# A change to a kernel

A Trainium2 kernel in raw Bass. Each change is traced through the code before it is run; then its result is given, and at the end why.

## The inputs

From the reference program:

~~~python
kernel_name = 'mk_macaron_d2_jaxref_r8_693ff9'
~~~

The reference program's inputs, by name, type and shape:

~~~text
L0_attn_hidden_states: float32 [4, 1024, 128]
L0_attn_in_proj_w: float32 [512, 128]
L0_attn_out_proj_w: float32 [128, 256]
L0_attn_conv_w_f: float32 [256, 4]
L0_attn_conv_b_f: float32 [256]
L0_attn_x_proj_w_f: float32 [40, 256]
L0_attn_dt_proj_w_f: float32 [256, 8]
L0_attn_dt_proj_b_f: float32 [256]
L0_attn_A_log_f: float32 [256, 16]
L0_attn_D_f: float32 [256]
L0_attn_conv_w_r: float32 [256, 4]
L0_attn_conv_b_r: float32 [256]
L0_attn_x_proj_w_r: float32 [40, 256]
L0_attn_dt_proj_w_r: float32 [256, 8]
L0_attn_dt_proj_b_r: float32 [256]
L0_attn_A_log_r: float32 [256, 16]
L0_attn_D_r: float32 [256]
L0_ffn_Wr1: float32 [128, 32]
L0_ffn_br1: float32 [32]
L0_ffn_Wr2: float32 [32, 8]
L0_ffn_br2: float32 [8]
L0_ffn_Ws1: float32 [128, 512]
L0_ffn_bs1: float32 [512]
L0_ffn_Ws2: float32 [512, 128]
L0_ffn_bs2: float32 [128]
L0_ffn_We1: float32 [8, 128, 512]
L0_ffn_be1: float32 [8, 512]
L0_ffn_We2: float32 [8, 512, 128]
L0_ffn_be2: float32 [8, 128]
L1_attn_w_in: float32 [384, 128]
L1_attn_b_in: float32 [384]
L1_attn_w_out: float32 [128, 128]
L1_attn_b_out: float32 [128]
L1_ffn_w1_w: float32 [512, 128]
L1_ffn_w1_s: float32 [512]
L1_ffn_w2_w: float32 [512, 128]
L1_ffn_w2_s: float32 [512]
L1_ffn_h1_w: float32 [512, 512]
L1_ffn_h1_s: float32 [512]
L1_ffn_h2_w: float32 [512, 512]
L1_ffn_h2_s: float32 [512]
L1_ffn_w3_w: float32 [128, 512]
L1_ffn_w3_s: float32 [128]
~~~

## The kernel

This version passes the check below. Parts that the changes do not touch are left out, as marked.

~~~python
from contextlib import ExitStack
import numpy as np
import concourse.bass as bass
from concourse import mybir
F32 = mybir.dt.float32
F32R = mybir.dt.float32r
ACT = mybir.ActivationFunctionType
ALU = mybir.AluOpType
AX = mybir.AxisListType.X
P = 128
NBATCH, SEQ = 4, 1024
TOKENS = NBATCH * SEQ
TILES = TOKENS // P
BLK = 512
NBLK = TOKENS // BLK
TPB = BLK // P
EPS = 1e-5
def wait(eng, sem, value):
    if not isinstance(value, int) or value > 0:
        eng.wait_ge(sem, value)
class Chain:
    def __init__(self, eng, sem, base=0):
        self.eng, self.sem, self.base, self.n = eng, sem, base, 0
# ... lines 24 to 29 left out
class Phase:
    def __init__(self, nc, ctx, tag):
        self.nc, self.ctx, self.tag, self.sems = nc, ctx, tag, []
    def sb(self, name, shape, dt=F32):
        return self.ctx.enter_context(self.nc.sbuf_tensor(f"{self.tag}_{name}", shape, dt))
    def ps(self, name, shape, dt=F32):
        return self.ctx.enter_context(self.nc.psum_tensor(f"{self.tag}_{name}", shape, dt))
    def sem(self, name):
        s = self.ctx.enter_context(self.nc.semaphore(f"{self.tag}_{name}"))
        self.sems.append(s)
        return s
# ... lines 41 to 43 left out
        last = [n for n in nums if n + 1 not in nums]
# ... lines 45 to 52 left out
        last = dve.bn_stats(stats[:, t, :], x_tile(t))
# ... lines 54 to 57 left out
        last = dve.bn_aggr(mv[:, t, :], stats[:, t, :])
    return last
class Returned:
# ... lines 61 to 83 left out
    def add(self, dve, ring, s_weighed, s_read, x, b, ch):
# ... lines 85 to 107 left out
def moe_ffn(nc, tag, x, ident, w, rows, tail, loads=None):
    E = 8
    KC = 4
# ... lines 111 to 121 left out
    with ExitStack() as ctx:
        ph = Phase(nc, ctx, tag)
        sb, sem = ph.sb, ph.sem
# ... lines 125 to 133 left out
        NWG, NXG, NYT, NXN, NOB, NOA = 4, 3, 3, 4, 8, 5
# ... lines 135 to 160 left out
        tot, cum, exc, dst = (sb(n, [P, E, TILES]) for n in ("tot", "cum", "exc", "dst"))
# ... lines 162 to 169 left out
        U = ph.ps("U", [P, 4, BLK])
        Y = ph.ps("Y", [P, 2, BLK])
        R = ph.ps("R", [P, BLK])
        T = ph.ps("T", [P, BLK])
        s_wr, s_ws, s_consts = sem("wr"), sem("ws"), sem("consts")
        s_wg, s_xg = rows["wg"], rows["xg"]
        s_st = [sem(f"st{i}") for i in range(NYT)]
        s_xst = [sem(f"xst{i}") for i in range(NXN)]
        s_cst, s_gch = sem("cst"), sem("gch")
        s_pre = sem("pre")
# ... lines 180 to 184 left out
        s_M, s_pos, s_dst, s_ej = sem("M"), sem("pos"), sem("dst"), sem("ej")
# ... lines 186 to 204 left out
        GROUPS = {(1, 2): (0, 1), (1, 3): (1, 3), (2, 0): (3, 4), (2, 1): (4, 5), (2, 2): (5, 6), (2, 3): (6, 8),
# ... lines 206 to 210 left out
        with nc.Block() as block:
            @block.sync
            def _(sp):
# ... lines 214 to 221 left out
                for j in range(JOBS):
                    sp.wait_ge(s_yo, SH + j + 1)
                    sp.dma_start(tail.orows[j * BLK:(j + 1) * BLK].rearrange("(t p) c -> p t c", p=P),
                                 yt[:, j % NYT, :].rearrange("p (t c) -> p t c", t=TPB))\
                      .then_inc(s_st[j % NYT], 16)
                for j in range(JOBS - NYT, JOBS):
                    sp.wait_ge(s_st[j % NYT], 16 * (j // NYT + 1))
            @block.tensor
            def _(pe):
                def norm_T(b):
# ... lines 232 to 234 left out
                    for t in range(TPB):
                        c = slice(t * P, (t + 1) * P)
                        mm = pe.transpose(U[:, b % 2, c], xn[:, b % NXN, c], ident[:])
                    mm.then_inc(s_xT, 1)
# ... lines 239 to 246 left out
                def logits(b):
                    pe.wait_ge(s_r1, b + 1)
                    for t in range(TPB):
                        at = (b * TPB + t) * E
                        mm = pe.matmul(T[:, at:at + E], r1[:, b % 2, t * P:(t + 1) * P], wr[:, P:P + E],
                                       start=True, stop=True)
                    mm.then_inc(s_lg, 1)
# ... lines 254 to 278 left out
                def down(u):
# ... lines 280 to 286 left out
                    for k in range(KC):
# ... lines 288 to 291 left out
                        mm = pe.matmul(Y[:, q, :], w2h[:, v, c], hl[:, q, k, :], start=False, stop=(k == KC - 1))
                    mm.then_inc(s_dn, 1)
                def out_T(u):
                    pe.wait_ge(s_ye, u + 1)
                    wait(pe, s_yo, u)
                    for t in range(TPB):
                        c = slice(t * P, (t + 1) * P)
                        mm = pe.transpose(R[:, c], ysb[:, u % 2, c], ident[:])
                    mm.then_inc(s_yT, 1)
                def rows_T(j):
# ... lines 302 to 307 left out
                    for t in range(TPB):
                        c = slice(t * P, (t + 1) * P)
                        mm = pe.transpose(T[:, c], xg[:, j % NXG, c], ident[:])
                    mm.then_inc(s_xT, 1)
# ... lines 312 to 324 left out
                pe.wait_ge(s_pre, 2)
# ... lines 326 to 347 left out
            def _(act):
                def split_x(b):
                    act.wait_ge(s_xT, b + 1)
                    act.activation(xh[:, b, :], U[:, b % 2, :], ACT.Copy).then_inc(s_xh, 1)
# ... lines 352 to 356 left out
                def rows_high(u):
                    act.wait_ge(s_xT, u + 1)
                    act.activation(xh[:, u % SH, :], T[:], ACT.Copy).then_inc(s_xh, 1)
# ... lines 360 to 375 left out
                for b in range(SH + 1):
# ... lines 377 to 380 left out
                    if b == 1:
                        act.wait_ge(s_ws, 16)
                        act.activation(w1h[:, 2, :], wg[:, SHARED, 0:BLK], ACT.Copy).then_inc(s_wsh, 1)
                    if b == 2:
                        act.activation(w2h[:, 2, :], wg[:, SHARED, BLK:2 * BLK], ACT.Copy).then_inc(s_wsh, 1)
# ... lines 386 to 393 left out
            def _(dve):
# ... lines 395 to 480 left out
                def experts():
# ... lines 482 to 485 left out
                    dve.tensor_scalar(widx[:], ejc[:], C["part"], None, ALU.add).then_inc(s_ej, 1)
# ... lines 487 to 517 left out
                def take(u):
                    dve.wait_ge(s_yT, u + 1)
                    if u < SH:
                        xb = x[:, u * BLK:(u + 1) * BLK]
                        dve.scalar_tensor_tensor(xb, R[:], 0.5, xb, ALU.mult, ALU.add).then_inc(s_yo, 1)
                    else:
                        j = u - SH
                        if j >= NYT:
                            dve.wait_ge(s_st[j % NYT], 16 * (j // NYT))
# ... lines 527 to 548 left out
                dve.tensor_tensor(wr1l[:], wr[:, 0:P], wr1h[:].bitcast(F32), ALU.subtract).then_inc(s_pre, 2)
# ... lines 550 to 593 left out
            def _(pool):
                def rstd_of(b):
                    at = slice(b * TPB, (b + 1) * TPB)
                    pool.wait_ge(s_mv, b + 1)
                    pool.tensor_tensor(veps[:, at], mv[:, at, 1], eps[:], ALU.add).then_inc(s_ve, 1)
# ... lines 599 to 619 left out
                pool.memset(root_e[:], float(np.exp(0.5))).then_inc(s_cst, 1)
# ... lines 621 to 639 left out
def ternary_ffn(nc, tag, x, ident, w, stores=None, back=None):
    KC = 4
# ... lines 642 to 644 left out
    with ExitStack() as ctx:
        ph = Phase(nc, ctx, tag)
        sb, sem = ph.sb, ph.sem
        NW = 2 + KC + KC + 1
# ... lines 649 to 661 left out
        U = ph.ps("U", [P, 4, BLK])
        Y = ph.ps("Y", [P, 2, BLK])
        T = ph.ps("T", [P, 2, BLK])
# ... lines 665 to 704 left out
        with nc.Block() as block:
# ... lines 706 to 716 left out
            def _(pe):
# ... lines 718 to 722 left out
                def stage(i, s, a, first=False, after=None):
# ... lines 724 to 726 left out
                    for k in range(KC):
# ... lines 728 to 735 left out
                        else:
# ... lines 737 to 739 left out
                            for c in range(KC):
# ... lines 741 to 743 left out
                                mm = passes(U[:, n % 4, :], 2 + KC * (s - 1) + c, k, a, hh[:, a, src, c, :],
                                            hl[:, a, src, c, :], c == 0, c == KC - 1)
                            mm.then_inc(s_up, 1)
                def output(i, a):
                    wait(pe, s_yc, 2 * (i - 1) + a + 1)
                    for c in range(KC):
                        pe.wait_ge(s_hl, i * NHID + hid(2, a, c) + 1)
                        mm = passes(Y[:, a, :], NW - 1, c, a, hh[:, a, 0, c, :], hl[:, a, 0, c, :],
                                    c == 0, c == KC - 1)
                    mm.then_inc(s_y, 1)
                def norm_T(i, a):
                    pe.wait_ge(s_xn, 2 * i + a + 1)
                    wait(pe, s_x, 2 * (i - 1))
                    for t in range(TPB):
                        mm = pe.transpose(T[:, a, t * P:(t + 1) * P], xn[:, a, t, :], ident[:])
                    mm.then_inc(s_xT, 1)
                def sum_T(i, a):
                    pe.wait_ge(s_yc, 2 * i + a + 1)
                    pe.wait_ge(s_xl, 2 * (i + 1) + a + 1)
                    for t in range(TPB):
                        mm = pe.transpose(T[:, a, t * P:(t + 1) * P], outT[:, a, t * P:(t + 1) * P], ident[:])
                    mm.then_inc(s_aT, 1)
# ... lines 766 to 789 left out
            def _(act):
                def split_x(i, a):
                    act.wait_ge(s_xT, 2 * i + a + 1)
                    wait(act, s_up, (i - 1) * NPROD + first_prod[0, a] + 2 * KC)
                    act.activation(xh[:, a, :], T[:, a, :], ACT.Copy).then_inc(s_xh, 1)
                def high(i, a, k):
                    act.wait_ge(s_ud, i * DVE_READS + KC * a + k + 1)
                    act.activation(hh[:, a, 0, k, :], hf[:, k, :], ACT.Copy).then_inc(s_hh, 1)
                def split(n):
                    act.wait_ge(s_wst[n % 4], 16 * (n // 4 + 1))
                    act.activation(wh[:, n, :], wst[:, n % 4, :], ACT.Copy).then_inc(s_wsc, 1)
# ... lines 801 to 847 left out
            def _(dve):
# ... lines 849 to 868 left out
                def stage(i, s, a, first=False, ch=None):
                    for k in range(KC):
                        h = hid(s, a, k)
                        if s == 0:
# ... lines 873 to 876 left out
                            dve.scalar_tensor_tensor(hf[:, k, :], U[:, (n + 1) % 4, :],
                                                     scal[:, KC + k:KC + k + 1], raw[:, k, :],
                                                     ALU.mult, ALU.mult).then_inc(s_ud, 1)
# ... lines 880 to 905 left out
                def update(i, a):
                    dve.wait_ge(s_aT, 2 * i + a + 1)
                    xb = x[:, bass.ds((2 * i + a) * BLK, BLK)]
                    dve.scalar_tensor_tensor(xb, T[:, a, :], 0.5, xb, ALU.mult, ALU.add).then_inc(s_x, 1)
# ... lines 910 to 953 left out
            def _(pool):
                def rstd_of(i, a):
                    b = 2 * i + a
                    pool.wait_ge(s_mv, b + 1)
                    pool.tensor_tensor(veps[:, a], mv[:, a, :, 1], eps[:], ALU.add).then_inc(s_ve, 1)
# ... lines 959 to 968 left out
                head, rest = range(TPB), range(TPB, 2 * TPB)
# ... lines 970 to 985 left out
def mamba(nc, tag, x, ident, w, back):
    NS = 16
    DBC = 2 * 2 * NS
    DBL = DBC + 8
    HALF = 2
# ... lines 991 to 993 left out
    TAPS = 4
# ... lines 995 to 1044 left out
    with ExitStack() as ctx:
        ph = Phase(nc, ctx, tag)
        sb, sem = ph.sb, ph.sem
# ... lines 1048 to 1075 left out
        diag = sb("diag", [P, 2, HALF, P])
        ring = sb("ring", [P, 4, 2 * BLK])
        Y = ph.ps("Y", [P, HALF, BLK])
        BX = ph.ps("BX", [P, 2 + BRING, BLK])
        O = ph.ps("O", [P, BLK])
        crow = nc.dram_tensor(f"{tag}_crow", (4, NS, BLK), F32, kind="Internal").ap()
        s_ldw, s_ld, s_sel = sem("ldw"), sem("ld"), sem("sel")
        s_cst, s_aexp, s_wh, s_wc, s_wl, s_pre = (sem(n) for n in ("cst", "aexp", "wh", "wc", "wl", "pre"))
# ... lines 1084 to 1086 left out
        s_pad, s_xn, s_xh = sem("pad"), sem("xn"), sem("xh")
# ... lines 1088 to 1099 left out
        GROUPS = (slice(0, TPB), slice(TPB, TPS)) + tuple(slice(i * TPS, (i + 1) * TPS) for i in range(1, NBATCH))
# ... lines 1101 to 1103 left out
        LOADS = ((vecs[:], w["vecs"]), (xpw[:], w["x_proj"]), (dtw[:], w["dt_proj"]), (alog[:], w["A_log"]),
# ... lines 1105 to 1124 left out
        def chunk(c):
            return slice(c * BLK, (c + 1) * BLK)
        def padded(c, shift=0):
            return slice(PADW + c * BLK + shift, PADW + (c + 1) * BLK + shift)
        with nc.Block() as block:
            @block.sync
            def _(sp):
                sp.dma_start(wi[:], w["in_proj"]).then_inc(s_ldw, 16)
                sp.dma_start(taps, w["conv_rows"]).then_inc(s_ldw, 16)
                for dst, src in LOADS:
                    sp.dma_start(dst, src).then_inc(s_ld, 16)
# ... lines 1136 to 1143 left out
            def _(pe):
# ... lines 1145 to 1157 left out
                def o_use(b, v, use):
# ... lines 1159 to 1162 left out
                    if kind == "T":
                        pe.wait_ge(s_xn, 2 * i + c + 1)
                        for t in range(TPB):
                            mm = pe.transpose(O[:, t * P:(t + 1) * P], xn[:, t, :], ident[:])
                    elif kind == "x":
                        f = slice(part * P, (part + 1) * P)
                        for s in range(TAPS):
# ... lines 1170 to 1173 left out
                            mm = pe.matmul(O[:], wch[:, e, k, f], xl[:, at], start=False, stop=s == TAPS - 1)
                    elif kind == "z":
# ... lines 1176 to 1178 left out
                        mm = pe.matmul(O[:], wzh[:, f], xl[:, padded(c)], start=False, stop=True)
                    elif kind == "xp":
# ... lines 1181 to 1184 left out
                        for h in range(HALF):
                            mm = pe.matmul(O[0:DBL, :], xpw[:, e, h, :], xs[:, tb % 4, h, :],
                                           start=h == 0, stop=h == 1)
                    elif kind == "dt":
                        pe.wait_ge(s_dbl, tb + 1)
                        mm = pe.matmul(O[:], dtw[:, e, part, :], dbl[:, tb % 2, :], start=True, stop=True)
                    else:
                        pe.wait_ge(s_g, 4 * i + (2 if c else 4))
                        for t in range(TPB):
                            for h in range(HALF):
                                mm = pe.matmul(O[:, t * P:(t + 1) * P], ys[:, h, c, t * P:(t + 1) * P],
                                               wo[:, h, :], start=h == 0, stop=h == 1)
                    mm.then_inc(s_O, 1)
# ... lines 1198 to 1219 left out
                for b in range(-1, NB + 1):
# ... lines 1221 to 1223 left out
                    if b == 0:
                        pe.wait_ge(s_pre, 3)
                        rows(0, 0)
                        rows(0, 1)
                    for v in range(NS):
                        if (b, v) == (-1, 1):
                            pe.wait_ge(s_wl, 2)
                        if (b, v) == (-1, 5):
                            pe.wait_ge(s_ld, 16 * len(LOADS))
# ... lines 1233 to 1241 left out
            def _(act):
                nc.scalar.preload_act_table_set("silu_and_others")
                act.wait_ge(s_cst, 4)
                act.activation(xh[:, 0:PADW], pads[:], ACT.Copy).then_inc(s_pad, 1)
                act.activation(xl[:, 0:PADW], pads[:], ACT.Copy).then_inc(s_pad, 1)
                act.activation(xh[:, PADW + SEQ:], pads[:], ACT.Copy).then_inc(s_pad, 1)
                act.activation(xl[:, PADW + SEQ:], pads[:], ACT.Copy).then_inc(s_pad, 1)
                act.wait_ge(s_ldw, 32)
                act.activation(wzh[:], wi[:, 256:512], ACT.Copy).then_inc(s_wh, 1)
# ... lines 1251 to 1259 left out
                act.activation(wcv[0], taps, ACT.Copy).then_inc(s_wh, 1)
# ... lines 1261 to 1263 left out
                act.wait_ge(s_ld, 16 * len(LOADS))
                def o_read(b, v, use):
# ... lines 1266 to 1270 left out
                    if kind == "T":
                        act.activation(xh[:, padded(c)], O[:], ACT.Copy).then_inc(s_xh, 1)
# ... lines 1273 to 1279 left out
                    elif kind == "x":
                        act.activation(xs[:, tb % 4, part, :], O[:], ACT.Copy).then_inc(s_Oa, 1)
                    elif kind == "z":
                        wait(act, s_g, 4 * i)
                        act.activation(zs[:, part, c, :], O[:], ACT.Copy).then_inc(s_Oa, 1)
                    elif kind == "xp":
                        wait(act, s_crow, 16 * tb)
                        act.activation(dbl[:, tb % 2, :], O[0:DBL, :], ACT.Copy).then_inc(s_dbl, 1)
                        act.activation(bcs[0:DBC, tb % 4, :], O[0:DBC, :], ACT.Copy).then_inc(s_Oa, 1)
# ... lines 1289 to 1336 left out
                def drain_y(b):
                    _, _, c = place(b)
                    act.wait_ge(s_y, UB * (b + 1))
                    for h in range(HALF):
                        act.activation(ys[:, h, c, :], Y[:, h, :], ACT.Copy).then_inc(s_ye, 1)
                for b in range(-1, NB + 1):
                    uses, silu = uses_of(b), silus_of(b)
                    if b == 0:
                        act.wait_ge(s_pre, 3)
# ... lines 1346 to 1371 left out
            def _(dve):
# ... lines 1373 to 1384 left out
                def gate(b):
# ... lines 1386 to 1388 left out
                    for h in range(HALF):
                        dve.tensor_tensor(ys[:, h, c, :], zs[:, h, c, :], Y[:, h, :], ALU.mult).then_inc(s_g, 1)
                def product(G):
                    return BX[:, row_bank(G // 2) if G % 2 else half_bank(G // 2), :]
                def scan(G):
# ... lines 1394 to 1407 left out
                    dve.tensor_tensor_scan(out, a, bb, init, ALU.mult, ALU.add).then_inc(s_scan, 1)
# ... lines 1409 to 1417 left out
                for b in range(-1, NB + 1):
                    uses = uses_of(b)
                    for v in range(NS):
                        if has_scan(b):
# ... lines 1422 to 1429 left out
                            dve.tensor_tensor(both_banks(Q), u[:, b % 2, :, :],
                                              BX[:, row_bank(Q), :].unsqueeze(1).broadcast_to([P, HALF, BLK]),
                                              ALU.mult).then_inc(s_bx, 2)
# ... lines 1433 to 1451 left out
                        if slot_of(b, 2, "out")(v):
# ... lines 1453 to 1455 left out
                            dve.tensor_tensor(xb, xb, O[:], ALU.add).then_inc(s_Od, 1)
                        if b < 0:
                            if slot_of(b, 3, "dt")(v):
                                _, part, _ = uses[v - 3]
                                dve.wait_ge(s_ln, part + 1)
                                dve.tensor_tensor(rl[:, part, :], rl[:, part, :], ln[:], ALU.add).then_inc(s_sr, 1)
# ... lines 1462 to 1471 left out
                            if slot_of(b, 6, "dt")(v):
                                _, part, _ = uses[v - 6]
                                dve.wait_ge(s_dt, part + 1)
                                dve.tensor_tensor(u[:, 0, part, :], dt[:, 0, part, :], xs[:, 0, part, :],
                                                  ALU.mult).then_inc(s_u, 1)
                        if (b, v) == (-1, 3):
                            returned(1)
                            statistics(GROUPS[1])
                            dve.wait_ge(s_ld, 16 * len(LOADS))
# ... lines 1481 to 1484 left out
                            last.then_inc(s_pre, 1)
                            dve.wait_ge(s_sel, 16)
                            dve.tensor_copy(sel[0:DBC], sels).then_inc(s_pre, 1)
                            dve.wait_ge(s_cst, 5)
                            zeros = H[DBC:P, :, 0:BLK]
                            dve.tensor_scalar(sel[DBC:P].rearrange("p (a n) c -> p a (n c)", a=RING), zeros,
                                              0.0, None, ALU.mult).then_inc(s_rest, 1)
                            dve.tensor_scalar(bcs[DBC:P], zeros, 0.0, None, ALU.mult).then_inc(s_rest, 1)
                            dve.wait_ge(s_aexp, 1)
                            dve.tensor_scalar(aneg[:], aneg[:], -1.0, None, ALU.mult).then_inc(s_pre, 1)
            @block.gpsimd
            def _(pool):
# ... lines 1497 to 1501 left out
                def root(n):
                    t = GROUPS[n]
                    pool.wait_ge(s_mv, n + 1)
                    pool.tensor_scalar(veps[:, t], mv[:, t, 1], EPS, None, ALU.add).then_inc(s_ve, 1)
# ... lines 1506 to 1508 left out
                    pool.tensor_tensor(mv[:, t, 1], mv[:, t, 0], rstd[:, t], ALU.mult).then_inc(s_ve, 1)
                    pool.wait_ge(s_ve, 3 * n + 3)
                    pool.tensor_scalar(mv[:, t, 1], mv[:, t, 1], -1.0, None, ALU.mult).then_inc(s_rstd, 1)
# ... lines 1512 to 1521 left out
                for b in range(-1, NB):
                    uses = uses_of(b)
                    for v in range(NS):
# ... lines 1525 to 1528 left out
                        if has_scan(b):
                            for h in range(HALF):
# ... lines 1531 to 1535 left out
                                pool.tensor_tensor(hc[:, G % HCRING, :], H[:, s, span], cb[:, v % RING, :],
                                                   ALU.mult).then_inc(s_hc, 1)
# ... lines 1538 to 1545 left out
                        if slot_of(b, 6, "dt")(v):
                            _, part, tb = uses[v - 6]
                            pool.wait_ge(s_dt, 2 * tb + part + 1)
                            pool.tensor_tensor(u[:, tb % 2, part, :], dt[:, tb % 2, part, :], xs[:, tb % 4, part, :],
                                               ALU.mult).then_inc(s_u, 1)
# ... lines 1551 to 1560 left out
                        if slot_of(b, 3, "dt")(v):
                            _, part, tb = uses[v - 3]
                            pool.wait_ge(s_ln, 2 * tb + part + 1)
                            pool.tensor_tensor(rl[:, part, :], rl[:, part, :], ln[:], ALU.add).then_inc(s_sr, 1)
        ph.clear()
def attention(nc, tag, x, ident, w):
# ... lines 1567 to 1572 stand in the diff
    PR = 2 * GH
    SU = [(t, c, j) for t, c in ((3, 0), (2, 0), (0, 0), (1, 0), (4, 0), (5, 0), (5, 1), (6, 0), (4, 1), (6, 1),
                                 (7, 0), (7, 1)) for j in range(GH)]
    STEPS = [(c, kt) for c in range(NCH) for kt in range(TPB * (c + 1))]
    NS, NT = len(SU), len(STEPS)
    SPS = NS // NT
    DIAG = [v for v, (c, kt) in enumerate(STEPS) if kt >= TPB * c]
    def slot_uses(stage, g):
        if stage == "tail":
# ... lines 1582 to 1584 left out
        if stage == "pre":
            uses.update({-7: ("xT", 0, 0, 0), -6: ("xT", 0, 0, 1), -5: ("K", 0, 0, 0), -4: ("K", 0, 0, 1),
# ... lines 1587 to 1593 left out
        if stage != "last" or g + 2 < GROUPS:
            rel, n = (g + 2) // GROUPS, (g + 2) % GROUPS
            uses.update({0: ("K", rel, n, 0), 2: ("K", rel, n, 1), 4: ("Q", rel, n, 0), 5: ("Q", rel, n, 1),
# ... lines 1597 to 1599 left out
        if stage in ("mid", "last"):
# ... lines 1601 to 1604 left out
        if stage in ("first", "mid") and g == 1:
# ... lines 1606 to 1612 left out
    def total(w, stage, keep=lambda g, v: True):
# ... lines 1614 to 1626 left out
        last = SLOTS[prev][-1]
        return base(w, stage, i) - total(w, prev, lambda gg, vv: gg == last and vv > v)
    def steps(stage):
        return range(-7, NT) if stage == "pre" else range(9) if stage == "tail" else range(NT)
    def use_before(stage, g, v, back):
        v -= back
        if v < 0 and stage != "pre":
# ... lines 1634 to 1638 left out
    def has_exp(stage):
        return stage not in ("pre", "tail")
    def has_max(stage, g):
        return stage != "tail" and not (stage == "last" and g + 1 == GROUPS)
    def all_slots(slot):
        slot("pre", 0, -1)
# ... lines 1645 to 1651 left out
        slot("tail", NBATCH, 0)
    with ExitStack() as ctx:
        ph = Phase(nc, ctx, tag)
        sb, sem = ph.sb, ph.sem
        NW = 2 * GROUPS
        wst = sb("wst", [P, NW, P])
        wh, wl = sb("wh", [P, NW, P], F32R), sb("wl", [P, NW, P], F32R)
        wvs = sb("wvs", [P, GROUPS * GH * VW])
        wvh, wvl = sb("wvh", [P, GROUPS * GH * VW], F32R), sb("wvl", [P, GROUPS * GH * VW], F32R)
        vb = sb("vb", [P, GROUPS * GH * VW])
# ... lines 1662 to 1670 stand in the diff
        veps, rstd = sb("veps", [P, TILES]), sb("rstd", [P, TILES])
# ... lines 1672 to 1678 stand in the diff
        pt = sb("pt", [P, PR, BLK])
        ov = sb("ov", [P, NCH, BLK])
        rs = sb("rs", [P, TPB, GH])
        on = sb("on", [P, TPS, P])
        oT = sb("oT", [P, NCH, BLK])
        att, pos = sb("att", [P, BLK]), sb("pos", [P, BLK])
        W = ph.ps("W", [P, 6, BLK])
        PV = ph.ps("PV", [P, BLK])
        M = ph.ps("M", [P, BLK])
        s_ld, s_cst, s_wh, s_pre = sem("ld"), sem("cst"), sem("wh"), sem("pre")
        s_bsc = sem("bsc")
        s_mv, s_ve, s_rstd = sem("mv"), sem("ve"), sem("rstd")
# ... lines 1691 to 1704 stand in the diff
            return W[:, v + 5, :] if early(v) else M[:]
        def chunk(c):
            return slice(c * BLK, (c + 1) * BLK)
        def tile(t):
            return slice(t * P, (t + 1) * P)
        def head(j):
            return slice(ROWS * j, ROWS * (j + 1))
        with nc.Block() as block:
            @block.sync
            def _(sp):
                for dst, src in LOADS:
                    sp.dma_start(dst, src).then_inc(s_ld, 16)
            @block.tensor
            def _(pe):
                def passes(out, ah, al, bh, bl):
                    pe.matmul(out, ah, bh, start=True, stop=False)
                    pe.matmul(out, al, bh, start=False, stop=False)
                    return pe.matmul(out, ah, bl, start=False, stop=True)
                def max_unit(G, g, s):
# ... lines 1724 to 1737 stand in the diff
                    if kt == 0 and j == 0:
                        pe.wait_ge(s_Md, through("D", stage, i, g, 1) if c else through("D", stage, i, g - 1, 7))
# ... lines 1740 to 1747 stand in the diff
                    r = max(0, kt - TPB * c)
                    if kt == 0:
                        wait(pe, s_ov, 2 * G + c)
                    for j in range(GH):
# ... lines 1752 to 1757 left out
                        pe.matmul(PV[head(j), r * P:], V[:, kt, g * GH + j, :], pt[:, u % PR, 0:BLK - r * P],
                                  start=kt == 0, stop=kt == TPB * (c + 1) - 1).then_inc(s_pv, 1)
                def m_use(stage, i, g, v, use):
                    kind, rel, n, c = use
                    G = (i + rel) * GROUPS + n
                    if early(v):
                        if kind == "K" and c == 0:
                            pe.wait_ge(s_Md, through("D", stage, i, g, v - 1))
                        k = n if kind == "Q" else GROUPS + n
                        passes(out_bank(v), wh[:, k, :], wl[:, k, :], xh[:, chunk(c)], xl[:, chunk(c)])\
# ... lines 1768 to 1772 left out
                    if kind in ("max", "norm", "xT", "oT"):
# ... lines 1774 to 1784 left out
                        for t in range(TPB):
                            mm = pe.transpose(M[:, tile(t)], src[t], ident[:])
                    elif kind in ("Q", "K"):
                        k = n if kind == "Q" else GROUPS + n
                        mm = passes(M[:], wh[:, k, :], wl[:, k, :], xh[:, chunk(c)], xl[:, chunk(c)])
                    elif kind == "V":
                        f = slice(n * GV, (n + 1) * GV)
                        for t in range(TPB):
                            tt = tile(TPB * c + t)
                            mm = passes(M[:, t * GV:(t + 1) * GV], xh[:, tt], xl[:, tt],
                                        wvh[:, f], wvl[:, f])
                    else:
                        for t in range(TPB):
                            mm = pe.matmul(M[:, tile(t)], oT[:, c, tile(t)], wo[:], start=True, stop=True)
                    mm.then_inc(s_M, 1)
                def slot(stage, i, g):
                    G = i * GROUPS + g
# ... lines 1802 to 1814 stand in the diff
                                value_step(G, g, v - 1)
                            if j == 1 and v == 0 and stage != "pre" and (stage, g) != ("first", 0):
                                value_step(G - 1, (g - 1) % GROUPS, NT - 1)
                        if v in uses:
                            m_use(stage, i, g, v, uses[v])
                all_slots(slot)
            @block.scalar
            def _(act):
# ... lines 1823 to 1830 stand in the diff
                    u = v * GH + j
                    n = (i * GROUPS + g) * NT * GH + u
                    act.wait_ge(s_T, n + 1)
                    wait(act, s_pv, n - PR + 1)
                    act.activation(pt[:, u % PR, 0:BLK - r * P], W[:, 3 + u % 3, 0:BLK - r * P],
                                   ACT.Exp).then_inc(s_exp, 1)
                def take_out(stage, i, g, c):
# ... lines 1838 to 1841 left out
                    act.activation(ov[:, c, :], PV[:], ACT.Copy).then_inc(s_ov, 1)
                def m_read(stage, i, g, v, use, j):
                    kind, rel, n, c = use
                    if kind in ("Q", "K") and j < 2:
                        G = (i + rel) * GROUPS + n
                        m, k = (c, GROUPS + n) if kind == "K" else (2 + c, n)
                        if j == 0:
                            act.wait_ge(s_M, through("M", stage, i, g, v))
                            wait(act, s_st, 4 * G + m - 1)
# ... lines 1851 to 1855 left out
                    if kind in ("xT", "oT") and j == 0:
                        act.wait_ge(s_M, through("M", stage, i, g, v))
                        if kind == "xT":
                            act.activation(xh[:, chunk(c)], M[:], ACT.Copy).then_inc(s_xh, 1)
                        else:
                            act.activation(oT[:, c, :], M[:], ACT.Copy).then_inc(s_Ma, 1)
                def slot(stage, i, g):
                    for v in steps(stage):
# ... lines 1864 to 1867 left out
                        if v == 1 and stage != "pre" and (stage, g) != ("first", 0):
# ... lines 1869 to 1877 left out
            def _(dve):
# ... lines 1879 to 1886 left out
                def normalize(i):
                    for t in range(TPS):
                        last = dve.tensor_scalar(xn[:, t, :], x[:, bass.ds((i * TPS + t) * P, P)],
                                                 mv[:, bass.ds(i * TPS + t, 1), 0:1].rearrange("p a b -> p (a b)"),
                                                 rstd[:, bass.ds(i * TPS + t, 1)], ALU.subtract, ALU.mult)
# ... lines 1892 to 1895 left out
                dve.wait_ge(s_ld, 16 * len(LOADS))
                dve.tensor_tensor(bsc[:], bias[:], scale[:], ALU.mult).then_inc(s_bsc, 1)
                dve.wait_ge(s_wh, 2)
                dve.tensor_tensor(wl[:], wst[:], wh[:].bitcast(F32), ALU.subtract).then_inc(s_pre, 1)
                dve.tensor_tensor(wvl[:], wvs[:], wvh[:].bitcast(F32), ALU.subtract).then_inc(s_pre, 1)
                def max_unit(G, g, s):
                    t, c, j = SU[s]
                    n = G * NS + s
                    dve.wait_ge(s_S, n + 1)
                    if s == 0:
# ... lines 1906 to 1913 stand in the diff
                    dve.tensor_tensor(mx[:, g % 2, t, :], mx[:, g % 2, t, :], mx0[:, t - TPB, :], ALU.max)\
                       .then_inc(s_mx, 1)
                def m_read(stage, i, g, v, use, ch, j):
                    kind, rel, n, c = use
                    if kind in ("Q", "K", "oT"):
# ... lines 1919 to 1922 left out
                    if kind == "xT" and j == 0:
                        dve.wait_ge(s_xh, 2 * (i + rel) + c + 1)
                        last = dve.tensor_tensor(xl[:, chunk(c)], M[:], xh[:, chunk(c)].bitcast(F32), ALU.subtract)
                    if kind == "max" and j == 0:
                        q = Q[:, n, chunk(c)]
                        last = dve.tensor_tensor(q, q.bitcast(F32), M[:], ALU.add)
                    if kind == "norm":
# ... lines 1930 to 1932 left out
                        if j == 1:
                            ch.join()
                            out = on[:, TPB * c:TPB * (c + 1), n * GH * HD:(n + 1) * GH * HD]
                            last = dve.tensor_tensor(out.rearrange("p t (j d) -> p t j d", j=GH),
                                                     m4[:, :, :, 0:HD],
                                                     rs[:].unsqueeze(3).broadcast_to((P, TPB, GH, HD)), ALU.mult)
                    if kind == "V" and j == 0:
                        last = dve.tensor_tensor(V[:, TPB * c:TPB * (c + 1), n * 2 * GH:(n + 1) * 2 * GH, 0:VW],
                                                 M[:, 0:TPB * GV].rearrange("p (t h e) -> p t h e", t=TPB, e=VW),
                                                 vb[:, n * GV:(n + 1) * GV].rearrange("p (h e) -> p h e", e=VW)
                                                 .unsqueeze(1).broadcast_to((P, TPB, 2 * GH, VW)), ALU.add)
                    if kind == "O":
                        xb = x[:, bass.ds((i + rel) * SEQ + c * BLK, BLK)]
                        if j == 0:
                            ch.step(dve.tensor_tensor(att[:].rearrange("p (t f) -> p t f", t=TPB),
                                                      M[:].rearrange("p (t f) -> p t f", t=TPB),
                                                      bo[:].unsqueeze(1).broadcast_to((P, TPB, P)), ALU.add))
                        if j == 1:
                            ch.join()
                            ch.step(dve.scalar_tensor_tensor(pos[:], att[:], 0.0, xb, ALU.max, ALU.add))
                        if j == 2:
                            ch.join()
                            last = dve.scalar_tensor_tensor(xb, att[:], 0.0, pos[:], ALU.min, ALU.add)
                    if last is not None:
                        last.then_inc(s_Md, 1)
                def stack(stage, i, g, v, use):
                    kind, rel, n, c = use
# ... lines 1960 to 1970 stand in the diff
                    G = i * GROUPS + g
                    if g == SLOTS[stage][0]:
                        chain[0] = Chain(dve, s_gch, 2 + base("C", stage, i))
                    for v in steps(stage):
# ... lines 1975 to 1987 left out
                        if before and before[0][0] in ("Q", "K"):
# ... lines 1989 to 1998 left out
            def _(pool):
# ... lines 2000 to 2002 left out
                def rstd_of(n, t):
                    pool.wait_ge(s_mv, n + 1)
                    pool.tensor_scalar(veps[:, t], mv[:, t, 1], EPS, None, ALU.add).then_inc(s_ve, 1)
# ... lines 2006 to 2013 left out
                def split_max(stage, i, slot, G, g, c):
                    if c == 0:
                        pool.wait_ge(s_max, G * NS + TPB * GH)
# ... lines 2017 to 2022 left out
                    pool.tensor_tensor(mxh[:, c, :, :], src, zero[:], ALU.add).then_inc(s_pch, 1)
# ... lines 2024 to 2027 left out
                def mask_step(i, g, v):
                    pool.wait_ge(s_exp, ((i * GROUPS + g) * NT + v + 1) * GH)
                    pool.tensor_tensor(spare[:, DIAG.index(v) % 4:DIAG.index(v) % 4 + 1], zero[:, 0, 0:1], zero[:, 0, 0:1],
                                       ALU.add)
# ... lines 2032 to 2066 stand in the diff
        ph.clear()
def macaron_program(nc, hidden, identity, out, moe, mam, tern, att):
    PAD = 2 * TPB
    with ExitStack() as ctx:
        x = ctx.enter_context(nc.sbuf_tensor("x", [P, (TILES + PAD) * P], F32))
        ident = ctx.enter_context(nc.sbuf_tensor("ident", [P, P], F32))
        s_load = ctx.enter_context(nc.semaphore("load"))
        s_store = ctx.enter_context(nc.semaphore("store"))
        s_head = ctx.enter_context(nc.semaphore("head"))
# ... lines 2076 to 2088 left out
        with nc.Block() as block:
            @block.sync
            def _(sp):
                sp.dma_start(x_tiles[:, 0:TPB], h_tiles[:, 0:TPB]).then_inc(s_head, 16)
                sp.dma_start(ident[:], identity).then_inc(s_head, 16)
# ... lines 2094 to 2110 left out
def moe_layout(inp):
    g = lambda n: inp["L0_ffn_" + n]
    E, H, HID = g("be2").shape[0], g("Wr1").shape[1], g("Ws1").shape[1]
# ... lines 2114 to 2158 left out
def ternary_layout(inp):
# ... lines 2160 to 2162 left out
    return {
        "w": np.concatenate([g("w1_w").T[None], g("w2_w").T[None], square("h1_w"), square("h2_w"), w3]),
        "scales": np.concatenate([g(n).reshape(-1, P).T for n in ("w1_s", "w2_s", "h1_s", "h2_s", "w3_s")], 1),
    }
def attention_layout(inp):
    g = lambda n: inp["L1_attn_" + n]
    w_in, b_in = g("w_in"), g("b_in")
    HEADS, HD, GH, ROWS = 16, 8, 4, 32
    GROUPS = HEADS // GH
    wqk = np.zeros((P, 2, GROUPS, GH, ROWS), np.float32)
    bqk, low = np.zeros((2, GROUPS, GH, ROWS), np.float32), np.zeros((2, GROUPS, GH, ROWS), np.float32)
    scale = np.ones((2, GROUPS, GH, ROWS), np.float32)
    for kind in range(2):
# ... lines 2176 to 2183 left out
    scale[0] = np.float32(1.0 / np.sqrt(HD))
    wv, bv = np.zeros((P, HEADS, HD + 1), np.float32), np.ones((HEADS, HD + 1), np.float32)
    wv[:, :, :HD] = w_in[2 * P:].T.reshape(P, HEADS, HD)
    bv[:, :HD] = b_in[2 * P:].reshape(HEADS, HD)
    cols = lambda a: a.reshape(2 * GROUPS, P).T
    return {
# ... lines 2190 to 2196 stand in the diff
    from concourse.bass_utils import run_bass_kernel_spmd
    inp = {k: np.asarray(v) for k, v in inputs.items()}
    nc = bacc.Bacc("TRN2", target_bir_lowering=False, num_devices=1)
    arrays = {}
    def tensor(name, a):
        arrays[name] = np.ascontiguousarray(a)
        return nc.dram_tensor(name, a.shape, mybir.dt.from_np(a.dtype), kind="ExternalInput").ap()
    hidden = tensor("hidden", inp["L0_attn_hidden_states"])
    identity = tensor("identity", np.eye(P, dtype=np.float32))
# ... lines 2206 to 2208 left out
    out = nc.dram_tensor("out", (NBATCH, SEQ, P), F32, kind="ExternalOutput").ap()
    macaron_program(nc, hidden, identity, out, *groups)
    return run_bass_kernel_spmd(nc, [arrays], core_ids=[0]).results[0]["out"]
~~~

## The check

Each version is built for the chip and then run in the instruction-level simulator with its race detector on. The run must end, and the outputs must be finite and agree with the reference within bounds. A version can fail by a data race, a semaphore race, a deadlock, NaN or inf, wrong values, a read of memory that it has not written, or a refusal by the build. The simulator fills memory that was never written with NaN and refuses most reads of bytes that still belong to an earlier tile. The race detector takes semaphore waits and drains, with what follows from them, as order. Queue order serves between TensorE's matmuls and transposes, except in the row-tile case below; on another engine it does not order a compute instruction's write after an earlier compute instruction's read, whatever the distance. It also counts as data races, when nothing orders them, two engines on one PSUM bank and 32-partition quadrant, reads included; two matmuls from different row tiles of one tiling mode into one bank and quadrant; and two Pool instructions in which different Q7 cores both read or both write the same 16 partitions, the cores being counted from each operand's start partition. A wait on an engine's compute instruction covers its earlier compute instructions. Most reads of SBUF or PSUM bytes last written under another tensor's name are refused, padding included.

## Change 1, to the kernel above

~~~diff
--- before.py
+++ after.py
@@ -1567,6 +1567,7 @@
     GROUPS, GH = 4, 4
     HD = 8
     ROWS = P // GH
+    LEAST = -3.0e38
     NCH, TPS = SEQ // BLK, SEQ // P
     VW = HD + 1
     GV = 2 * GH * VW
@@ -1662,9 +1663,7 @@
         bias, scale, low = sb("bias", [P, NW]), sb("scale", [P, NW]), sb("low", [P, NW])
         bsc = sb("bsc", [P, NW])
         wo, bo = sb("wo", [P, P]), sb("bo", [P, P])
-        mask, heads = sb("mask", [P, P]), sb("heads", [P, GH])
-        idr, mneg = sb("idr", [P, P], F32R), sb("mneg", [P, P], F32R)
-        stk = sb("stk", [P, 2, BLK], F32R)
+        mask, masked = sb("mask", [P, BLK]), sb("masked", [P, 3, BLK])
         mhalf, zero = sb("mhalf", [P, TILES]), sb("zero", [P, TPB, GH])
         spare = sb("spare", [P, 4])
         stats, mv = sb("stats", [P, TILES, 6]), sb("mv", [P, TILES, 2])
@@ -1672,7 +1671,7 @@
         xn = sb("xn", [P, TPS, P])
         xh, xl = sb("xh", [P, SEQ], F32R), sb("xl", [P, SEQ], F32R)
         qf, qh = sb("qf", [P, 2, BLK]), sb("qh", [P, 2, BLK], F32R)
-        Q, K = sb("Q", [P, GROUPS, SEQ], F32R), sb("K", [P, GROUPS * GH, SEQ], F32R)
+        Q, K = sb("Q", [P, GROUPS, SEQ], F32R), sb("K", [P, GROUPS, SEQ], F32R)
         V = sb("V", [P, TPS, GROUPS * GH, ROWS])
         mx, mx0, mxh = sb("mx", [P, 2, TPS, GH]), sb("mx0", [P, TPS - TPB, GH]), sb("mxh", [P, 2, TPB, GH], F32R)
         mt = sb("mt", [P, NCH, TPB, P])
@@ -1691,14 +1690,14 @@
         s_gch, s_pch = sem("gch"), sem("pch")
         s_xn, s_xh = sem("xn"), sem("xh")
         s_M, s_Md, s_Ma = sem("M"), sem("Md"), sem("Ma")
-        s_st, s_k = sem("st"), sem("k")
+        s_st = sem("st")
         s_S, s_max = sem("S"), sem("max")
         s_mx, s_sp = sem("mx"), sem("sp")
         s_T, s_exp, s_pm = sem("T"), sem("exp"), sem("pm")
         s_pv, s_ov = sem("pv"), sem("ov")
         LOADS = ((wst[:], w["w_qk"]), (wvs[:], w["w_v"]), (vb[:], w["b_v"]), (bias[:], w["b_qk"]),
                  (scale[:], w["scale"]), (low[:], w["low"]), (wo[:], w["w_out"]), (bo[:], w["b_out"]),
-                 (mask[:], w["mask"]), (heads[:], w["heads"]))
+                 (mask[:], w["mask"]))
         def early(v):
             return -5 <= v <= -2
         def out_bank(v):
@@ -1724,14 +1723,9 @@
                     t, c, j = SU[s]
                     n = G * NS + s
                     cols = min(BLK, (t + 1) * P - c * BLK)
-                    diag = c == t // TPB
                     wait(pe, s_max, n - 2)
-                    out = W[:, s % 3, 0:cols]
-                    mm = pe.matmul(out, Q[:, g, tile(t)], K[:, g * GH + j, c * BLK:c * BLK + cols],
-                                   start=True, stop=not diag)
-                    if diag:
-                        mm = pe.matmul(W[:, s % 3, cols - P:cols], idr[:], mneg[:], start=False, stop=True)
-                    mm.then_inc(s_S, 1)
+                    pe.matmul(W[:, s % 3, 0:cols], Q[head(j), g, tile(t)], K[head(j), g, c * BLK:c * BLK + cols],
+                              start=True, stop=True).then_inc(s_S, 1)
                 def exp_unit(stage, i, g, v, j):
                     c, kt = STEPS[v]
                     r = max(0, kt - TPB * c)
@@ -1740,8 +1734,8 @@
                     u = v * GH + j
                     n = (i * GROUPS + g) * NT * GH + u
                     wait(pe, s_exp, n - 2)
-                    pe.matmul(W[:, 3 + u % 3, 0:BLK - r * P], K[:, g * GH + j, tile(kt)],
-                              Q[:, g, c * BLK + r * P:(c + 1) * BLK],
+                    pe.matmul(W[:, 3 + u % 3, 0:BLK - r * P], K[head(j), g, tile(kt)],
+                              Q[head(j), g, c * BLK + r * P:(c + 1) * BLK],
                               start=True, stop=True).then_inc(s_T, 1)
                 def value_step(G, g, v):
                     c, kt = STEPS[v]
@@ -1802,13 +1796,12 @@
                     uses = slot_uses(stage, g)
                     for v in steps(stage):
                         if v == -5:
-                            pe.wait_ge(s_pre, 3)
+                            pe.wait_ge(s_pre, 2)
                         for j in range(GH):
                             if has_exp(stage):
                                 exp_unit(stage, i, g, v, j)
                             if has_max(stage, g) and v >= 0:
                                 if v == 0 and j == 0:
-                                    pe.wait_ge(s_k, 2 * G + 4)
                                     pe.wait_ge(s_st, 4 * G + 8)
                                 max_unit(G + 1, (g + 1) % GROUPS, SPS * v + j)
                             if j == 1 and v > 0 and has_exp(stage):
@@ -1823,8 +1816,6 @@
                 act.wait_ge(s_ld, 16 * len(LOADS))
                 act.activation(wh[:], wst[:], ACT.Copy).then_inc(s_wh, 1)
                 act.activation(wvh[:], wvs[:], ACT.Copy).then_inc(s_wh, 1)
-                act.activation(idr[:], ident[:], ACT.Copy)
-                act.activation(mneg[:], mask[:], ACT.Copy).then_inc(s_pre, 1)
                 def exp_unit(i, g, v, j):
                     c, kt = STEPS[v]
                     r = max(0, kt - TPB * c)
@@ -1906,8 +1897,12 @@
                         wait(dve, s_sp, 2 * (G - 1))
                     last = c == t // TPB
                     dst = mx[:, g % 2, t, j:j + 1] if last else mx0[:, t - TPB, j:j + 1]
-                    dve.tensor_reduce(dst, W[:, s % 3, 0:min(BLK, (t + 1) * P - c * BLK)], AX, ALU.max)\
-                       .then_inc(s_max, 1)
+                    cols = min(BLK, (t + 1) * P - c * BLK)
+                    if last:
+                        dve.tensor_tensor_reduce(masked[:, s % 3, 0:cols], W[:, s % 3, 0:cols], mask[:, BLK - cols:],
+                                                 1.0, LEAST, ALU.add, ALU.max, dst).then_inc(s_max, 1)
+                    else:
+                        dve.tensor_reduce(dst, W[:, s % 3, 0:cols], AX, ALU.max).then_inc(s_max, 1)
                 def both_chunks(G, g, t):
                     n = max(s for s in range(NS) if SU[s][0] == t)
                     dve.wait_ge(s_max, G * NS + n + 1)
@@ -1960,11 +1955,7 @@
                     G = (i + rel) * GROUPS + n
                     m, k = (c, GROUPS + n) if kind == "K" else (2 + c, n)
                     dve.wait_ge(s_Ma, through("A", stage, i, g, v))
-                    if kind == "K":
-                        wait(dve, s_k, 2 * (G - 1) + c + 1)
-                        out = stk[:, c, :]
-                    else:
-                        out = Q[:, n, chunk(c)]
+                    out = (K if kind == "K" else Q)[:, n, chunk(c)]
                     dve.scalar_tensor_tensor(out, qh[:, m % 2, :].bitcast(F32), low[:, k:k + 1],
                                              qf[:, m % 2, :], ALU.mult, ALU.add).then_inc(s_st, 1)
                 def slot(stage, i, g):
@@ -2032,35 +2023,15 @@
                     d = pt[:, (v % 2) * GH:(v % 2 + 1) * GH, 0:P]
                     pool.affine_select(out=d, in_=d, compare_op=ALU.is_ge, fill=0.0, base=0,
                                        pattern=[[0, GH], [1, P]], channel_multiplier=-1).then_inc(s_pm, 1)
-                def keys(G, n, c, js):
-                    if js[0] == 0:
-                        pool.wait_ge(s_ld, 16 * len(LOADS))
-                        pool.wait_ge(s_st, 4 * G + c + 1)
-                    for j in js:
-                        last = pool.tensor_scalar(K[:, n * GH + j, chunk(c)], stk[:, c, :].bitcast(F32),
-                                                  heads[:, j:j + 1], 1.0, ALU.mult, ALU.mult)
-                    if js[-1] == GH - 1:
-                        last.then_inc(s_k, 1)
                 def slot(stage, i, g):
                     G = i * GROUPS + g
-                    n = (g + 2) % GROUPS
-                    ahead = stage not in ("last", "tail") or (stage == "last" and g + 2 < GROUPS)
-                    if stage == "pre":
-                        keys(0, 0, 0, range(GH))
-                        keys(0, 0, 1, range(GH))
-                        keys(1, 1, 0, range(GH))
-                        keys(1, 1, 1, range(GH))
                     if has_exp(stage):
                         split_max(stage, i, g, G, g, 1)
                         for v in DIAG[:TPB]:
                             mask_step(i, g, v)
-                            if ahead and v >= 2:
-                                keys(G + 2, n, 0, range(2 * (v - 2), 2 * (v - 1)))
                     if has_max(stage, g):
                         split_max(stage, i, g, G + 1, (g + 1) % GROUPS, 0)
                     if has_exp(stage):
-                        if ahead:
-                            keys(G + 2, n, 1, range(GH))
                         for v in DIAG[TPB:]:
                             mask_step(i, g, v)
                 all_slots(slot)
@@ -2190,7 +2161,7 @@
         "w_qk": wqk.reshape(P, 2 * GROUPS, P), "b_qk": cols(bqk), "scale": cols(scale), "low": cols(low),
         "w_v": wv.reshape(P, -1), "b_v": np.broadcast_to(bv.reshape(1, -1), (P, HEADS * (HD + 1))),
         "w_out": g("w_out").T, "b_out": np.broadcast_to(g("b_out"), (P, P)),
-        "mask": np.triu(np.full((P, P), -1e30, np.float32), 1), "heads": np.repeat(np.eye(GH, dtype=np.float32), ROWS, 0),
+        "mask": np.pad(np.triu(np.full((P, P), -1e30, np.float32), 1), ((0, 0), (3 * P, 0))),
     }
 def kernel(**inputs):
     import concourse.bacc as bacc
~~~

### Trace

1. The diff, hunk by hunk.
 - 1567: a constant `LEAST = -3.0e38`.
 - 1662: `mask` becomes [P, 512]; `masked` [P, 3, 512] is new; `heads`, `idr`, `mneg` and `stk` go.
 - 1672: K shrinks from 16 to 4 planes of SEQ.
 - 1691: `s_k` and the `heads` load go.
 - 1724 and 1740: both score matmuls contract over the 32 partitions `head(j)`; the mask matmul goes. W banks 0-2 and 3-5.
 - 1802: `s_pre` count 3 to 2; the `s_k` wait goes.
 - 1823: ACT loses two copies and one `s_pre` increment.
 - 1906: DVE adds the mask and takes the max in one `tensor_tensor_reduce`.
 - 1960: DVE writes K directly.
 - 2032: Pool loses `keys`.
 - 2190: the DRAM mask is padded on the left.

2. Space and loads. K falls from 16·1024·4 = 65536 to 16384 bytes per partition; `masked` adds 6144 and the wider mask 1536. The total falls. `LOADS` now holds nine entries, and every visible wait uses `16 * len(LOADS)`, so the count follows the list. `np.pad(..., ((0, 0), (3 * P, 0)))` gives [128, 512] float32, the shape of `mask`.

3. Mask alignment. For (t, c) = (3, 0), cols = 512 and `mask[:, 0:]` has its triangle in columns 384-511, the keys of tile 3. For (0, 0), cols = 128 and `mask[:, 384:]` is the triangle alone. For (7, 1), cols = 1024 − 512 = 512, as for tile 3; for (4, 1), 128. The triangle is -1e30 where key exceeds query, with query on the partition. The removed `idr` product added that same matrix at `cols - P:cols`. Off-diagonal units such as (4, 0) keep the plain reduce.

4. The new DVE instruction. Its inputs are W (PSUM) and `mask` (SBUF); the Trainium skill's PSUM page allows at most one PSUM tensor input, so this is legal. `masked` is an SBUF output and `dst` a [P, 1] slice of `mx`. Arguments in order read as scale 1.0, initial value LEAST, add, max, accumulator. -3.0e38 is finite in fp32 and lies below -1e30, so the maximum over the allowed keys wins. The builder's signature for this call is not printed, which leaves some risk of a refusal. `mask` is loaded before use: DVE has `dve.wait_ge(s_ld, 16 * len(LOADS))` ahead of every unit.

5. Does a rewrite of `masked[:, s % 3]` race with the earlier write? Unit n on DVE begins with `dve.wait_ge(s_S, n + 1)`. PE issues matmul n after `wait(pe, s_max, n - 2)`, which is the completion of DVE unit n−3. So slot s%3 was written before the wait, through DVE, PE and back. NS = 24 is a multiple of 3, so the slot continues across groups (s = 0 follows s = 21). Ordered on every trip. `masked` has no reader.

6. Row tiles. `Q[head(j), ...]` and `K[head(j), ...]` both start at partition 32j, so the tile rows are 0, 32, 64, 96, the starts the skill's TensorE page accepts. Neighbouring matmuls may now run concurrently. Do two row tiles write one bank without order?
 - Max units: s = 0, 1, 2 go to banks 0, 1, 2; s = 3 (j = 3) goes to bank 0 where j = 0 wrote. It waits for `s_max` ≥ 1, and DVE's unit 0 waited for `s_S` ≥ 1. Ordered by semaphore. At n = 24 the wait is 22, unit 21, the last user of bank 0.
 - Exp units: NT = 4 + 8 = 12 steps, 48 units per group; u = 3 waits for `s_exp` ≥ 1, set by ACT after `s_T`. 48 is a multiple of 3, so the next group continues the ring.
 - The two sets use disjoint banks, and PV and M are separate tensors.

7. Early users of W. For v = -5..-2, `out_bank` gives W banks 0-3, written with full rows and read by ACT. The first max unit, in "pre" with G = -1, comes after `pe.wait_ge(s_st, 4 * G + 8)` = 4. Those four increments are DVE's stacks for K0, K1, Q0, Q1 of group 0, each after `dve.wait_ge(s_Ma, ...)`. ACT's readings are therefore done, including bank 3 before the first exp unit. The row-tile change meets no unordered earlier access there.

8. K's readiness without `s_k`. `s_st` is now incremented on the write of K itself. Max units of group G+1 run in slot G after `s_st` ≥ 4(G+2), all four chunks of group G+1. Exp units of group G run in slot G, after slot G−1's wait for 4G+4. For G = 0, "pre" waited for 4; for the last slot, which has no max, the slot before waited. All 128 rows of K are written by the stack, so `head(j)` reads no unwritten byte.

9. K's reuse. In slot G DVE writes plane (g+2)%4, last read by exp units of group G−2 in slot G−2. The stack waits for `s_Ma`, ACT waited for `s_M`, and that M matmul stands after the slot G−2 matmuls on PE; a wait on it covers those. Slot G itself reads planes g and g+1, disjoint from g+2. No race.

10. Values. Before, K's plane for head j was zero outside its 32 rows, so the 128-row sum equalled the 32-row sum. The max correction that DVE adds to Q lies in a head's own rows as far as the printed layout shows. The scores keep their meaning; K gets its F32R write from the same formula as Q.

11. `s_pre`. Remaining increments: DVE after `wl` and after `wvl`, 2 in all; `pe.wait_ge(s_pre, 2)` matches. No printed line reads `idr`, `mneg`, `stk` or `heads` any more.

12. Pool without `keys`: which orders went with its `s_st` waits? In slot G, `split_max` for c = 0 used to follow a wait on K of G+2; it now follows `mask_step` for v = 0..3, which wait on `s_exp` through step 3 of slot G, reaching PE through `s_T`. For c = 1 the preceding waits are the steps v = 8..11 of slot G−1, later than the removed one. `split_max` also waits on `s_max`; its lines 2017-2022 are left out. In "pre" nothing has yet read `mxh`. `spare` columns repeat after four diagonal steps, and the `s_exp` waits remain.

13. Deadlock. The only removed links are Pool to PE and Pool to DVE. PE's wait for `s_st` in slot G needs stacks queued in slot G−1, or "pre" for G = 0. No new wait was added, so no cycle forms.

14. Weighing. The riskiest access is the score matmul by row tiles into a three-bank ring; `wait(pe, s_max, n - 2)` and `wait(pe, s_exp, n - 2)` close it. The remaining doubt is the builder's acceptance of F32R at row tile 96 and of the fused reduce, for which no printed line gives a fault. The forecast is that it passes.

Verdict before the run: it passes the check (chance of passing: 80 in 100).

### Result

The version passed the check. It also gave the right result on a Trainium2 chip.

## Why change 1 passed

A near version failed with a data race:

~~~text
RaceCondition: Single-core race (core 0)
WRITE(a1_masked) without proper synchronization with prior op WRITE(a1_masked) which is DVE instruction #2437, but this WRITE is only synchronized with DVE instructions through #2436.
Prior Instruction I-30573 : DVE TENSOR_TENSOR_REDUCE_ADD_MAX wait:S[a1_S]>=1 out=[dt.float32@a1_masked_set:[[1024, 128], [1, 512]], dt.float32@a1_mx_set+12:[[64, 128], [1, 1]]] in=[dt.float32@a1_W_set:[[3072, 128], [1, 512]], dt.float32@a1_mask_set:[[512, 128], [1, 512]], -300000000000000000000000000000000000000, 1] isa_opcode=174 verify=True op_name=TENSOR_TENSOR_REDUCE_ADD_MAX rd1_en=True subdim=0 shape=CustomDveShape.TTSS imm2=0.0 row=1 perf_max=0 stateful=False 
[cut]
~~~

From that version to this one:

~~~diff
--- before.py
+++ after.py
@@ -1664,5 +1664,5 @@
         bsc = sb("bsc", [P, NW])
         wo, bo = sb("wo", [P, P]), sb("bo", [P, P])
-        mask, masked = sb("mask", [P, BLK]), sb("masked", [P, 2, BLK])
+        mask, masked = sb("mask", [P, BLK]), sb("masked", [P, 3, BLK])
         mhalf, zero = sb("mhalf", [P, TILES]), sb("zero", [P, TPB, GH])
         spare = sb("spare", [P, 4])
@@ -1893,5 +1893,4 @@
                     t, c, j = SU[s]
                     n = G * NS + s
-                    dve.wait_ge(s_ld, 16 * len(LOADS))
                     dve.wait_ge(s_S, n + 1)
                     if s == 0:
@@ -1901,5 +1900,5 @@
                     cols = min(BLK, (t + 1) * P - c * BLK)
                     if last:
-                        dve.tensor_tensor_reduce(masked[:, s % 2, 0:cols], W[:, s % 3, 0:cols], mask[:, BLK - cols:],
+                        dve.tensor_tensor_reduce(masked[:, s % 3, 0:cols], W[:, s % 3, 0:cols], mask[:, BLK - cols:],
                                                  1.0, LEAST, ALU.add, ALU.max, dst).then_inc(s_max, 1)
                     else:
~~~

The place most easily broken is `masked`, a buffer that nothing reads but that DVE rewrites on every diagonal unit. The code decides it: before matmul n PE executes `wait(pe, s_max, n - 2)`, so DVE units 0 to n−3 are complete; DVE unit n then executes `dve.wait_ge(s_S, n + 1)`. DVE is thus ordered after its own unit n−3, not after n−2.

The near version had `masked` as [P, 2, BLK], indexed by `s % 2`, so unit n rewrote the slot of unit n−2. The message's prior write, I-30573, waits for `S[a1_S]>=1` and writes `a1_mx_set+12`, which is unit 0 (t = 3, j = 0). The later write is cut from the message; it is likely unit 2, whose matmul has the value 0 and so no wait at all. "Only synchronized with DVE instructions through #2436" stops one short of #2437.

With three slots unit 3 meets unit 0, and matmul 3 waits for `s_max` ≥ 1. The ring then has the same depth as the W banks of the max units, and 48 units per group keep it in phase. Queue order on DVE does not serve for the checker. The simulator pass and the chip result are reported; no chip run of the near version is shown.

The trace in hindsight. The forecast was right, and step 5 decided it: three slots, protected by unit n−3's completion.

Step 5 is false in "NS = 24" and "s = 0 follows s = 21": `SU` has 12 pairs times `GH` 4, so NS = 48 and the last user of slot 0 is s = 45. At n = 48 the wait is 46, which covers unit 45, so the finding stands.

Step 13 is false in "The only removed links are Pool to PE and Pool to DVE": ACT's `s_pre` increment to PE and Pool's `s_st` wait on DVE also went.

Step 12's sentence on c = 1 is false for the first slot: the slot before it is "pre", which has no mask steps; `mxh[:, 1]` is first written there, so the finding stands.

Steps 7, 10 and 12 rested partly on left-out lines. The result settles the doubt in steps 4 and 14: the build takes the fused reduce and the matmuls at row tile 96.

To carry over. When a scratch output is added to an instruction inside a ring, check that its slot count is not below the distance back to the last unit that the existing waits cover: here a slot may be rewritten only at distance 3 or more, even though nothing reads it.
